# A change to a kernel

A Trainium2 kernel in raw Bass for eight cores. Each change is traced through the code before it is run; then its result is given, and at the end why.

## The inputs

From the reference program:

~~~python
kernel_name = 'mk_seq_postln_d1_jaxref_2048_fbcebd'
def setup_inputs(seed: int = 0):
    np.random.seed(seed)
    _w = jnp.asarray
    def _L0_attn_setup():
        import jax, jax.numpy as jnp
        import numpy as np
        D_MODEL = 2048
        N_HEADS = 16
        HEAD_DIM = D_MODEL // N_HEADS
        NEG_BIG = -1e+30
        key = jax.random.key(seed)
        ks = jax.random.split(key, 9)
        B, T = (2, 2048)
        s_in = 1.0 / np.sqrt(D_MODEL)
        s_hd = 1.0 / np.sqrt(D_MODEL)
        return {'q_input': jax.random.normal(ks[0], (B, T, D_MODEL), dtype=jnp.float32), 'Wq': jax.random.normal(ks[1], (D_MODEL, D_MODEL), dtype=jnp.float32) * s_in, 'bq': jnp.zeros((D_MODEL,), dtype=jnp.float32), 'Wk': jax.random.normal(ks[2], (HEAD_DIM, D_MODEL), dtype=jnp.float32) * s_in, 'bk': jnp.zeros((HEAD_DIM,), dtype=jnp.float32), 'Wv': jax.random.normal(ks[3], (HEAD_DIM, D_MODEL), dtype=jnp.float32) * s_in, 'bv': jnp.zeros((HEAD_DIM,), dtype=jnp.float32), 'Wo': jax.random.normal(ks[4], (D_MODEL, D_MODEL), dtype=jnp.float32) * s_hd, 'bo': jnp.zeros((D_MODEL,), dtype=jnp.float32)}
    _L0_attn_in = _L0_attn_setup()
    def _L0_ffn_setup():
        import jax, jax.numpy as jnp
        import numpy as np
        B, S, D, H = (4, 2048, 2048, 8192)
        def fwht(x):
            orig_shape = x.shape
            n = orig_shape[-1]
            x = x.reshape(-1, n)
            h = 1
            while h < n:
                xb = x.reshape(-1, n // (2 * h), 2, h)
                a = xb[:, :, 0, :]
                b = xb[:, :, 1, :]
                x = jnp.stack([a + b, a - b], axis=2).reshape(-1, n)
                h *= 2
            scale = jnp.asarray(1.0 / np.sqrt(n), dtype=x.dtype)
            return (x * scale).reshape(orig_shape)
        key = jax.random.key(seed)
        kx, k1, k2, k3 = jax.random.split(key, 4)
        x = jax.random.normal(kx, (B, S, D), dtype=jnp.float32)
        W1 = jax.random.normal(k1, (H, D), dtype=jnp.float32) * (1.0 / np.sqrt(D))
        W2 = jax.random.normal(k2, (D, H), dtype=jnp.float32) * (1.0 / np.sqrt(H))
        W3 = jax.random.normal(k3, (H, D), dtype=jnp.float32) * (1.0 / np.sqrt(D))
        return {'x': x, 'W1': W1, 'W2': W2, 'W3': W3}
    _L0_ffn_in = _L0_ffn_setup()
    _d = {
        "L0_attn_q_input": _L0_attn_in["q_input"],
        "L0_attn_Wq": _L0_attn_in["Wq"],
        "L0_attn_bq": _L0_attn_in["bq"],
        "L0_attn_Wk": _L0_attn_in["Wk"],
        "L0_attn_bk": _L0_attn_in["bk"],
        "L0_attn_Wv": _L0_attn_in["Wv"],
        "L0_attn_bv": _L0_attn_in["bv"],
        "L0_attn_Wo": _L0_attn_in["Wo"],
        "L0_attn_bo": _L0_attn_in["bo"],
        "L0_ffn_W1": _L0_ffn_in["W1"],
        "L0_ffn_W2": _L0_ffn_in["W2"],
        "L0_ffn_W3": _L0_ffn_in["W3"],
    }
    _x0 = _d["L0_attn_q_input"]
    _d["L0_attn_q_input"] = jax.random.normal(jax.random.fold_in(jax.random.key(seed), 1), (2, 4096, 2048), dtype=_x0.dtype)
    del _x0
    return _d
~~~

## The kernel

This version passes the check below. Parts that the changes do not touch are left out, as marked.

~~~python
import contextlib
import numpy as np
import ml_dtypes
import concourse.bass as bass
import concourse.mybir as mybir
from concourse.alu_op_type import AluOpType as ALU
from concourse.bass_utils import run_bass_kernel_spmd
F32 = mybir.dt.float32
BF16 = mybir.dt.bfloat16
U8 = mybir.dt.uint8
I32 = mybir.dt.int32
AF = mybir.ActivationFunctionType
AX = mybir.AxisListType
B, T, D, HN, HD, HF = 2, 4096, 2048, 16, 128, 8192
DC = D // 128
J = 8
NG = 4
SC = float(1.0 / np.sqrt(128.0))
FW = float(1.0 / np.sqrt(8192.0))
EPS_LN = 1.0e-5
SUM_LOW = float(np.float32(1e-20).view(np.int32))
SUM_HIGH = float(np.float32(1e20).view(np.int32))
def build_program():
    nc = bass.Bass("TRN2", target_bir_lowering=False)
    XBT = nc.dram_tensor("XBT", [D, T], BF16, kind="ExternalInput")
    XW = nc.dram_tensor("XW", [128, DC * 1536], BF16, kind="ExternalInput")
    XOWN = nc.dram_tensor("XOWN", [1024, D], F32, kind="ExternalInput")
    WQH = nc.dram_tensor("WQH", [12, 128, DC * 128], BF16, kind="ExternalInput")
    WKS = nc.dram_tensor("WKS", [128, DC * 128], BF16, kind="ExternalInput")
    WVS = nc.dram_tensor("WVS", [128, DC * 128], BF16, kind="ExternalInput")
    WOS = nc.dram_tensor("WOS", [4, 128, 16 * 512], BF16, kind="ExternalInput")
    W1S = nc.dram_tensor("W1S", [64, 128, DC * 128], BF16, kind="ExternalInput")
    W3S = nc.dram_tensor("W3S", [64, 128, DC * 128], BF16, kind="ExternalInput")
    W2S = nc.dram_tensor("W2S", [4, 32, 128, 1024], BF16, kind="ExternalInput")
    BQC = nc.dram_tensor("BQC", [128, 16], F32, kind="ExternalInput")
    BKC = nc.dram_tensor("BKC", [128, 1], F32, kind="ExternalInput")
    BVR = nc.dram_tensor("BVR", [128, 128], F32, kind="ExternalInput")
    BOR = nc.dram_tensor("BOR", [128, D], F32, kind="ExternalInput")
    CONSTI = nc.dram_tensor("CONSTI", [128, 256], BF16, kind="ExternalInput")
    MASKI = nc.dram_tensor("MASKI", [128, 128], BF16, kind="ExternalInput")
    EPSI = nc.dram_tensor("EPSI", [128, 2], F32, kind="ExternalInput")
    OUT = nc.dram_tensor("OUT", [J, 128, D], F32, kind="ExternalOutput")
    X1D = nc.dram_tensor("X1D", [J, 128, D], F32)
    stack = contextlib.ExitStack()
    with stack:
        ent = stack.enter_context
        def sem(name):
            return ent(nc.semaphore(name))
        GA = ent(nc.sbuf_tensor("GA", [128, 209920], U8))
        CB = ent(nc.sbuf_tensor("CB", [128, 256], BF16))
        BQ = ent(nc.sbuf_tensor("BQ", [128, 16], F32))
        BK = ent(nc.sbuf_tensor("BK", [128, 1], F32))
        BVB = ent(nc.sbuf_tensor("BVB", [128, 128], F32))
        RS = ent(nc.sbuf_tensor("RS", [128, 136], F32))
        BAD = ent(nc.sbuf_tensor("BAD", [128, 4], F32))
        BADB = ent(nc.sbuf_tensor("BADB", [128, 2], BF16))
        FLAG = ent(nc.sbuf_tensor("FLAG", [128, 1], I32))
        LNS = ent(nc.sbuf_tensor("LNS", [128, 256], F32))
        EPSB = ent(nc.sbuf_tensor("EPSB", [128, 2], F32))
        PS = ent(nc.psum_tensor("PS", [128, 4096], F32))
        pb = [PS[:, i * 512:i * 512 + 512] for i in range(8)]
        dCB = sem("dCB")
        dMask = sem("dMask")
        dBQ = sem("dBQ")
        dEPS = sem("dEPS")
        dBK = sem("dBK")
        dBV = sem("dBV")
        dBO = sem("dBO")
        dWK = sem("dWK")
        dWV = sem("dWV")
        dXW = [sem("dXW%d" % i) for i in range(16)]
        dWQH = [sem("dWQH%d" % i) for i in range(6)]
        dXTB = [sem("dXTB%d" % i) for i in range(3)]
        dR = [sem("dR%d" % i) for i in range(8)]
        dWO = [sem("dWO%d" % i) for i in range(4)]
        dAT = [sem("dAT%d" % i) for i in range(2)]
        dX1T = sem("dX1T")
        dW1 = [sem("dW1%d" % i) for i in range(3)]
        dW3 = [sem("dW3%d" % i) for i in range(3)]
        dX1W = sem("dX1W")
# ... lines 81 to 96 left out
        vQ = sem("vQ")
        vV = sem("vV")
        vWarm = sem("vWarm")
        vInit = sem("vInit")
# ... lines 101 to 138 left out
        vSet = sem("vSet")
        zStopped = sem("zStopped")
        zCleared = sem("zCleared")
        block = ent(nc.Block())
        GB = GA.bitcast(BF16)
        GF = GA.bitcast(F32)
        def vb(off, n):
            return GB[:, off // 2: off // 2 + n]
        def vf(off, n):
            return GF[:, off // 4: off // 4 + n]
        O_R = 0
        O_WO = 65536
        O_B = 131072
        O_C = 163840
        O_KT = 163840
        O_VP = 172032
        O_MASK = 180736
        O_PB = 181248
        O_AN = 191488
        O_SAFE = 193536
        O_BO = 197632
        O_XTM = 205824
        O_XTB = 0
        O_WK = 49152
        O_WQ = 57344
        O_XW = 81920
        R = vf(O_R, J * D)
        kT = vb(O_KT, 4096)
        VW = 136
        vP = vb(O_VP, 32 * VW)
        vP3 = vP.rearrange("p (s x) -> p s x", x=VW)
        maskP = vb(O_MASK, 128)
        NP = 10
        pbuf = [vb(O_PB + i * 1024, 512) for i in range(NP)]
        attn = [vb(O_AN + i * 1024, 512) for i in range(2)]
        bo = vf(O_BO, 2048)
        x1tm = vb(O_XTM, 2048)
        q5 = vb(O_B, DC * 1024).rearrange("p (k g x h) -> p k g x h", k=J, g=NG, h=4)
        q4r = vb(O_B, DC * 1024).rearrange("p (k g x) -> p k g x", k=J, g=NG)
        x1T4 = vb(O_B, DC * 1024).rearrange("p (k c x) -> p k c x", k=J, c=DC)
        woB = [vb(O_WO + i * 16384, 8192) for i in range(4)]
        wkB = vb(O_WK, 2048)
        wvB = vb(O_WK + 4096, 2048)
        xtb = [vb(O_XTB + i * 16384, 8192) for i in (1, 2, 0)]
        wqh = [vb(O_WQ + i * 4096, 2048) for i in range(6)]
        xw3 = vb(O_XW, DC * 1536).rearrange("p (c x) -> p c x", c=DC)
        w1b = [vb(O_C + i * 4096, 2048) for i in range(3)]
        w3b = [vb(O_C + 12288 + i * 4096, 2048) for i in range(3)]
        O_SIL = O_C + 24576
# ... lines 188 to 191 left out
        O_SPARE = O_SIL + 14336
# ... lines 193 to 198 left out
        O_HID = [(O_WO, O_R), (O_WO + 32768, O_R + 32768)]
        def hid_off(t, th):
            return O_HID[th][t // 32] + t % 32 * 1024
        def sum_off(i, th):
            return O_HID[th][0] + i * 2048
        def diff_off(i, th):
            if i > 0:
                return O_HID[th][1] + (i - 1) * 2048
            return O_SPARE if th == 0 else O_HID[0][1] + 15 * 2048
        def out_tile(m_at, th):
            i, r = m_at // 4, m_at % 4
            return (sum_off(i, th) if r < 2 else diff_off(i, th)) + r % 2 * 1024
        O_X1 = [O_B + k * 8192 for k in range(4)] + [O_WO + k * 8192 for k in range(4)]
        x1 = [vf(o, 2048) for o in O_X1]
        maskA = vb(O_SAFE, 128)
        negm = vb(O_SAFE + 256, 512)
        ones32 = vb(O_SAFE + 1280, 128)
        split = vb(O_SAFE + 1536, 128).rearrange("p (j i) -> p j i", j=4)
        maxima = vf(O_SAFE + 1792, 32).rearrange("p (j b) -> p j b", j=4)
        rest = vf(O_SAFE + 1920, 4)
        IDN = CB[:, 0:128]
        H128 = CB[:, 128:256]
        NU = J * NG
        def n_exp(k, g):
            return NG * 4 * (k * (k + 1) // 2) + g * 4 * (k + 1)
        tiles = [(k, g, it) for k in range(J) for g in range(NG) for it in range(4 * (k + 1))]
        NT = len(tiles)
        def score_bank(n):
            return (0, 1, 7)[n % 3]
        def p_tile(n):
            return pbuf[n % NP]
        def quarter_of(k, it):
            return max(0, it - 4 * k)
        def n_diag(k, g, it):
            return 4 * (k * NG + g) + it - 4 * k + 1
        def av_bank(u):
            return 2 + 2 * (u % 2)
        NL = 12
# ... lines 237 to 240 left out
        def use_of(n):
            t, th = units[n]
            return t if t < 64 - NL or th == 0 else t + NL
        def last_unit(use):
            return max(n for n in range(128) if use_of(n) == use)
        def g_bank(n):
            return (2, 4, 0, 6)[n % 4]
        LAG = 3
        UT = 2 * NG
        def turn_after(u):
            return n_exp(*divmod(u + 1, NG)) + (3, 4, 5, 5, 5, 5, 5, 5)[u]
        def kv_at(blk, v, i, safe):
            if safe:
                return -1
            t = 1 + 10 * (blk - 6) + 5 * v
            return t + (4 * i // 64 if v else 4 * i // 16)
        def o_from(k):
            return 26 + 78 * k
        def o_at(k, i):
            if k < J - 2:
                return o_from(k) + 70 * i // 64 + 2 * (i // 16)
            return o_from(k) + 74 * i // 32 + 2 * (i // 16) if i < 32 else NT
        def o_bank(k, oc):
            if k < J - 2:
                return 6
            return (6, 6, 6, 0)[oc] if k == J - 2 else (1, 7, 6, 0)[oc]
        def rstd_at(k):
            return o_from(k) + 78
        def norm_at(k):
            n = o_from(k) + 80
            while tiles[n][2] < 2 or tiles[n][2] >= 4 * tiles[n][0] - 3:
                n += 1
            return n
        def load_at(nn):
            k, g, it = tiles[nn]
            if k == 2 and it == 4:
                return 2 + g
            return 6 + g if k == 3 and g < 2 and it == 9 else None
        def bo_at(nn):
            k, g, it = tiles[nn]
            if k in (1, 2) and it == 1:
                return 4 * (k - 1) + g
            if k in (3, 4) and it in (1, 3, 5, 7) and 4 * (k - 3) + g < 6:
                return 8 + 4 * (4 * (k - 3) + g) + it // 2
            return None
        def q_bank(h):
            return 2 * h if h < 4 else 2 * (h % 2)
        def k_bank(blk):
            return 6 if blk >= 6 else 4 + 2 * (blk % 2)
        def v_bank(blk):
            return 6 if blk >= 6 else 5 + 2 * (blk % 2)
        def row_stats(k):
            return LNS[:, k * 32:k * 32 + 32]
        def d_bank(ps_, tt):
            return (0, 1, 6, 7)[tt] if ps_ % 2 else 2 + tt
        ACOLS = 640
        def pieces(k):
            return [(640, 2048)] if k < 7 else [(640, 1344), (1344, 2048)]
        def heads(t):
            return t.rearrange("p (h x) -> p h x", h=4)
        def tensor_program(e, safe):
            def mm(out, lhsT, rhs, start, stop, tp=None):
                if tp is None:
                    return e.matmul(out, lhsT, rhs, start=start, stop=stop,
                                    skip_group_check=True)
                return e.matmul(out, lhsT, rhs, start=start, stop=stop,
                                skip_group_check=True, tile_position=tp)
            def q_mm(h, c, w):
                for th in range(2):
                    m = mm(pb[q_bank(h) + th][:], w, xw3[:, c, th * 512:th * 512 + 512],
                           c == 0, c == DC - 1)
                if c == DC - 1:
                    m.then_inc(tQ, 1)
            def q_head(h):
                e.wait_ge(dWQH[(h - 4) % 6], 16 * ((h - 4) // 6 + 1))
                e.wait_ge(sQ, h - 3 if h < 6 else h - 1)
                e.wait_ge(vQ, h - 3 if h < 6 else h - 1)
                for c in range(DC):
                    q_mm(h, c, wqh[(h - 4) % 6][:, c * 128:c * 128 + 128])
            def k_mm(blk, c):
                m = mm(pb[k_bank(blk)][:], wkB[:, c * 128:c * 128 + 128],
                       xtb[blk % 3][:, c * 512:c * 512 + 512], c == 0, c == DC - 1)
                if c == DC - 1:
                    m.then_inc(tK, 1)
            def v_mm(blk, i):
                kt, c = i // 16, i % 16
                m = mm(pb[v_bank(blk)][:, kt * 128:kt * 128 + 128],
                       xtb[blk % 3][:, c * 512 + kt * 128:c * 512 + kt * 128 + 128],
                       wvB[:, c * 128:c * 128 + 128], c == 0, c == DC - 1)
                if i == 63:
                    m.then_inc(tV, 1)
            def kv_block(blk):
                if blk == 0:
                    e.wait_ge(dWK, 16)
                    e.wait_ge(dWV, 16)
                    e.wait_ge(sQ, 4)
                    e.wait_ge(vQ, 4)
                elif blk >= 2:
                    e.wait_ge(sK, blk - 1)
                    e.wait_ge(vV, blk - 1)
                e.wait_ge(dXTB[blk % 3], 16 * (blk // 3 + 1))
                for c in range(DC):
                    k_mm(blk, c)
                for i in range(64):
                    v_mm(blk, i)
            e.wait_ge(vWarm, 1)
            for i in range(6):
                mm(pb[0][:], pbuf[0][:, 0:128], pbuf[0], True, True)
            for c in range(DC - 2):
                e.wait_ge(dXW[c], 16)
                for h in range(4):
                    q_mm(h, c, xw3[:, c, 1024 + h * 128:1024 + h * 128 + 128])
            e.wait_ge(dXW[DC - 2], 16)
            e.wait_ge(dXW[DC - 1], 16)
            for h in range(4):
                for c in (DC - 2, DC - 1):
                    q_mm(h, c, xw3[:, c, 1024 + h * 128:1024 + h * 128 + 128])
            for h in (4, 5, 6):
# ... lines 359 to 367 left out
            def turn(u):
                e.wait_ge(vAN, u + 1)
                for j in range(4):
                    m = mm(pb[av_bank(u)][:, j * 128:j * 128 + 128],
                           attn[u % 2][:, j * 128:j * 128 + 128], IDN, True, True)
                m.then_inc(tAT, 1)
            def av(k, g, it):
                u = k * NG + g
                nn = n_exp(k, g) + it
                if it == 0 and u >= 2:
                    e.wait_ge(vAT if u - 2 < UT else vAN, u - 1)
                if it == 0 and g == 0:
                    e.wait_ge(vV, k + 1)
                q0 = quarter_of(k, it)
                if it < 4 * k:
                    e.wait_ge(sE, nn + 1)
                else:
                    e.wait_ge(pMask, n_diag(k, g, it))
                for j in range(q0, 4):
                    o = av_bank(u) * 512 + j * 256
                    m = mm(PS[:, o:o + 129], p_tile(nn)[:, j * 128:j * 128 + 128],
                           vP3[:, it, 0:129], it == 0 and j % 2 == 0, it == 4 * k + j)
                m.then_inc(tAV, 1)
            def o_mm(k, i):
                oc, h = i // 16, i % 16
                c = 4 * k + oc
                if i == 0 and k < 2:
                    e.wait_ge(vAT, NG * (k + 1))
                elif i == 0:
                    e.wait_ge(dAT[0], 32 * (k - 1))
                    e.wait_ge(dAT[1], 32 * (k - 1))
                if h == 0 and k == 0:
                    e.wait_ge(dWO[oc], 16)
                if h == 0 and c == 0:
                    e.wait_ge(vV, 8)
                elif h == 0 and c < 27:
                    e.wait_ge(vO, c)
                elif h == 0 and c < 30:
                    e.wait_ge(sE, NT)
                elif h == 0:
                    e.wait_ge(vO, c - 3)
                m = mm(pb[o_bank(k, oc)][:], q5[:, k, h // 4, :, h % 4],
                       woB[oc][:, h * 512:h * 512 + 512], h == 0, h == HN - 1)
                if h == HN - 1:
                    m.then_inc(tO, 1)
            def beside(nn):
                for blk in (6, 7):
                    for c in range(16):
                        if kv_at(blk, 0, c, safe) == nn:
                            if c == 0:
                                e.wait_ge(dXTB[blk % 3], 48)
                                if blk == 6:
                                    e.wait_ge(sK, 6)
                                else:
                                    e.wait_ge(vV, 7)
                            k_mm(blk, c)
                    for i in range(64):
                        if kv_at(blk, 1, i, safe) == nn:
                            if i == 0:
                                e.wait_ge(sK, blk + 1)
                            v_mm(blk, i)
                for k in range(J - 1):
                    for i in range(64):
                        if o_at(k, i) == nn:
                            o_mm(k, i)
            n_max = 0
            def maxima_of(k, g):
# ... lines 435 to 437 left out
                for j in range(4):
                    q = q4r[:, k, g, j * 128:j * 128 + 128]
                    for b in range(k + 1):
                        if n_max > 0:
                            e.wait_ge(vM, n_max)
                        if u > 0 and j == 0 and b == 0:
                            e.wait_ge(vSh, u)
                        m = mm(pb[bank][:], q, kT[:, b * 512:b * 512 + 512], True, b < k)
                        if b == k:
                            m = mm(pb[bank][:, j * 128:j * 128 + 128], maskA, IDN, False, True)
                        m.then_inc(tM, 1)
                        n_max += 1
                e.wait_ge(vSplit, u + 1)
                for j in range(4):
                    m = mm(pb[bank][0:32, j * 128:j * 128 + 128], split[:, j, :], IDN, True, True)
                m.then_inc(tSh, 1)
                e.wait_ge(vSh, u + 1)
            e.wait_ge(dCB, 16)
            e.wait_ge(vInit, 1)
            e.wait_ge(sQ, 16)
            e.wait_ge(vQ, 16)
            if safe:
                beside(-1)
                e.wait_ge(vSet, 1)
            for k in range(J):
                for g in range(NG):
                    u = k * NG + g
                    for it in range(4 * (k + 1)):
# ... lines 466 to 468 left out
                        if nn == 2:
                            e.wait_ge(vV, 6)
                        if nn >= 3:
                            e.wait_ge(sE, nn - 2)
# ... lines 473 to 494 left out
            def chain(n, w, bank):
                th = units[n][1]
                for c in range(DC):
                    m = mm(pb[bank][:], w[:, c * 128:c * 128 + 128],
                           x1T4[:, 4 * th:4 * th + 4, c, :], c == 0, c == DC - 1)
                return m
            def h128(n):
                e.wait_ge(vHM, n + 1)
                mm(pb[g_bank(n)][:], H128, hbuf[n % 2], True, True).then_inc(tH, 1)
            for n in range(128):
                if n == 0:
# ... lines 506 to 520 left out
            def down(ps_, i, tt):
                if (ps_, tt) == (7, 3):
                    down_part(ps_, i, tt, 0, 256, pb[7][:, 0:256])
                    down_part(ps_, i, tt, 256, 512, pb[2][:, 0:256])
                else:
                    down_part(ps_, i, tt, 0, 512, pb[d_bank(ps_, tt)][:])
            def down_part(ps_, i, tt, c0, c1, out):
# ... lines 528 to 531 left out
                if i == 0 and ps_ > 1:
                    e.wait_ge(vD, 4 * (ps_ - 2) + tt + 1 if c0 == 0 else 25)
                d = mm(out, vb(out_tile(i, th) + tt * 256, 128),
                       w2b[pair % NW2][:, i % 2 * 512 + c0:i % 2 * 512 + c1], i == 0, i == 63)
# ... lines 536 to 541 left out
            for ps_ in range(8):
                last = 24 if ps_ == 7 else 4
                if ps_ == 1:
                    e.wait_ge(sHid, 128)
                if ps_ == 4 and not safe:
                    e.wait_ge(vFlag, 1)
                for i in range(64 - last):
                    for tt in range(4):
                        down(ps_, i, tt)
                    if ps_ == 0 and i == 7:
                        h128(127)
                    if ps_ == 3 and i == 32 and not safe:
                        e.wait_ge(vBad, 6)
                        e.wait_ge(vD, 12)
                        mm(pb[2][:, 0:1], H128, BADB[:, 0:1], True, True).then_inc(tBad, 1)
                for tt in range(4 if ps_ < 7 else 3):
                    for i in range(64 - last, 64):
                        down(ps_, i, tt)
            for i in range(64 - last, 64):
                down_part(7, i, 3, 0, 256, pb[7][:, 0:256])
            for i in range(64 - last, 64):
                down_part(7, i, 3, 256, 512, pb[2][:, 0:256])
            if not safe:
                with e.If(is_bad(e)):
                    restart(e)
                    tensor_program(e, True)
        def vector_program(e, safe):
            e.memset(vf(O_PB, 256), 0.0).then_inc(vWarm, 1)
            e.memset(vP3[:, :, 128:129], 1.0).then_inc(vInit, 1)
            def q_out(h):
                e.wait_ge(tQ, h + 1)
                e.tensor_scalar_add(q5[:, 4:8, h // 4, :, h % 4], heads(pb[q_bank(h) + 1]),
                                    BQ[:, h:h + 1]).then_inc(vQ, 1)
            def v_out(blk):
                e.wait_ge(tV, blk + 1)
                e.tensor_add(vP3[:, 4 * blk:4 * blk + 4, 0:128], heads(pb[v_bank(blk)]),
                             BVB[:].unsqueeze(1).to_broadcast([128, 4, 128])).then_inc(vV, 1)
            e.wait_ge(dBQ, 16)
            for h in range(7):
                q_out(h)
            e.wait_ge(dBV, 16)
            for blk in range(4):
                v_out(blk)
                q_out(7 + blk)
            q_out(11)
            v_out(4)
# ... lines 588 to 590 left out
            def divide(u):
# ... lines 592 to 601 left out
                elif u >= UT + 2:
                    e.wait_ge(dAT[u % 2], 16 * ((u - UT) // 2))
                e.tensor_mul(heads(attn[u % 2]), ps[:, :, 0:128],
                             rec.unsqueeze(2).to_broadcast([128, 4, 128])).then_inc(vAN, 1)
            def turned(u):
                k, g = u // NG, u % NG
                e.wait_ge(tAT, u + 1)
                e.tensor_copy(q4r[:, k, g, :], pb[av_bank(u)][:]).then_inc(vAT, 1)
            def o_out(k, oc):
                r = R[:, k * 2048 + oc * 512:k * 2048 + oc * 512 + 512]
                st = row_stats(k)
                e.wait_ge(pBO, 4 * k + oc + 1)
                e.wait_ge(tO, 4 * k + oc + 1)
                e.tensor_add(r, pb[o_bank(k, oc)][:], r).then_inc(vO, 1)
                e.wait_ge(vO, 4 * k + oc + 1)
                e.bn_stats(st[:, oc * 6:oc * 6 + 6], r).then_inc(vBN, 1)
                if oc == 3:
                    e.wait_ge(vBN, 4 * k + 4)
                    e.bn_aggr(st[:, 24:26], st[:, 0:24]).then_inc(vAggr, 1)
            def norm(k):
                st = row_stats(k)
                e.wait_ge(sRs, k + 1)
                e.wait_ge(dX1T, 16 * k)
                e.tensor_scalar(x1tm, R[:, k * 2048:k * 2048 + 2048], st[:, 24:25], st[:, 27:28],
                                op0=ALU.subtract, op1=ALU.mult).then_inc(vNM, 1)
            def beside(nn):
                for blk in (6, 7):
                    if kv_at(blk, 1, 63, safe) == nn:
                        v_out(blk)
                for k in range(J - 1):
                    for oc in range(4):
                        if o_at(k, 16 * oc + 15) == nn:
                            o_out(k, oc)
                    if k < J - 2 and norm_at(k) == nn:
                        norm(k)
            n_max = n_steps = 0
            def maxima_of(k, g):
# ... lines 639 to 641 left out
                for j in range(4):
                    for b in range(k + 1):
                        e.wait_ge(tM, n_max + 1)
                        w = 512 if b < k else 128 * j + 128
                        e.tensor_reduce(maxima[:, j, b:b + 1], pb[bank][:, 0:w], axis=AX.X,
                                        op=ALU.max).then_inc(vM, 1)
                        n_max += 1
                e.wait_ge(vM, n_max)
                e.tensor_reduce(rest, maxima[:, :, 0:k + 1], axis=AX.X, op=ALU.max)
                e.drain()
                e.tensor_scalar(rest, rest, -1e29, -1.0, op0=ALU.max, op1=ALU.mult)
                e.drain()
                for i in range(3):
# ... lines 655 to 661 left out
                e.tensor_copy(negm[0:32, :], pb[bank][0:32, :]).then_inc(vSh, 1)
            if safe:
                for blk in (6, 7):
                    v_out(blk)
                e.wait_ge(dMask, 16)
                e.tensor_scalar(maskA, maskP, 1.0, 1e30, op0=ALU.subtract, op1=ALU.mult)
                e.memset(ones32, 1.0)
                e.memset(vb(O_SAFE + 1536, 128), 0.0)
                e.drain().then_inc(vSet, 1)
            for k in range(J):
# ... lines 672 to 690 left out
            if not safe:
# ... lines 692 to 695 left out
                sums = RS.bitcast(I32)[:, 0:128]
                e.tensor_reduce(BAD[:, 0:1], sums, axis=AX.X, op=ALU.max).then_inc(vBad, 1)
                e.tensor_reduce(BAD[:, 1:2], sums, axis=AX.X, op=ALU.min).then_inc(vBad, 1)
                e.wait_ge(vBad, 3)
# ... lines 700 to 703 left out
            def residual(k):
                st = row_stats(k)
                r = R[:, k * 2048:k * 2048 + 2048]
                e.wait_ge(vNM, k + 1)
                e.tensor_scalar(r, r, st[:, 24:25], st[:, 27:28],
                                op0=ALU.subtract, op1=ALU.mult).then_inc(vX1, 1)
            done = 0
            def eight(i, th, q):
# ... lines 712 to 714 left out
                X = bfX.rearrange("p (t x) -> p t x", t=8)
                Xp = bfX.rearrange("p (a b x) -> p a b x", a=2, b=2)
                Yp = bfY.rearrange("p (a b x) -> p a b x", a=2, b=2)
                Y = bfY.rearrange("p (t x) -> p t x", t=8)
                if q == 0:
                    e.wait_ge(sHid, max(units.index((8 * i + t, th)) for t in range(8)) + 1)
                if done > 0:
                    e.wait_ge(vBf, done)
# ... lines 723 to 731 left out
            def four(h, j, th):
                nonlocal done
                v = vb(O_HID[th][h], 16384).rearrange("p (a j x) -> p a j x", a=4, j=8)[:, :, j, :]
                X = bfX.rearrange("p (a x) -> p a x", a=4)
# ... lines 736 to 744 left out
            def two(i, th):
                nonlocal done
                a = vb(sum_off(i, th), 1024)
                b = vb(O_HID[th][1] + i * 2048, 1024)
                e.wait_ge(vBf, done)
                if 16 * th + i > 0:
                    e.wait_ge(vLast, 16 * th + i)
                e.tensor_sub(vb(diff_off(i, th), 1024), a, b).then_inc(vBf, 1)
                e.tensor_add(a, a, b).then_inc(vLast, 1)
                done += 1
# ... lines 755 to 783 left out
            def add_stats(ps_, tt, c0, c1, ps, nth, into):
                k, dq = 4 * (ps_ // 4) + tt, ps_ % 4
                r = x1[k][:, dq * 512 + c0:dq * 512 + c1]
                e.tensor_add(r, ps, r).then_inc(vD, 1)
                e.wait_ge(vD, nth)
                e.bn_stats(into, r).then_inc(vBN2, 1)
            def stats2(k, i):
                return row_stats(k if k < 7 else 0)[:, 6 * i:6 * i + 6]
# ... lines 792 to 806 left out
            def normalise(k):
                st = row_stats(k)
                all_stats = st[:, 0:24] if k < 7 else row_stats(0)[:, 0:30]
                e.wait_ge(vBN2, 16 * (k // 4) + 12 + k % 4 + 1 + (k == 7))
                e.bn_aggr(st[:, 24:26], all_stats).then_inc(vAggr2, 1)
                e.wait_ge(vAggr2, k + 1)
                e.tensor_scalar_mul(st[:, 28:29], st[:, 24:25], -1.0).then_inc(vNeg2, 1)
                e.wait_ge(sRs2, k + 1)
                for c0, c1 in pieces(k):
                    x = x1[k][:, c0:c1]
                    e.tensor_scalar(x, x, st[:, 24:25], st[:, 27:28],
                                    op0=ALU.subtract, op1=ALU.mult).then_inc(vNM2, 1)
# ... lines 819 to 849 left out
        def scalar_program(e, safe):
            def q_out(h):
                e.wait_ge(tQ, h + 1)
                e.activation(q5[:, 0:4, h // 4, :, h % 4], heads(pb[q_bank(h)]), AF.Identity,
                             bias=BQ[:, h:h + 1]).then_inc(sQ, 1)
            def k_out(blk):
                e.wait_ge(tK, blk + 1)
                e.activation(kT[:, blk * 512:blk * 512 + 512], pb[k_bank(blk)][:], AF.Identity,
                             bias=BK[:]).then_inc(sK, 1)
            e.wait_ge(vWarm, 1)
            e.activation(pbuf[1][:, 0:2], pbuf[0][:, 0:2], AF.Identity)
            e.wait_ge(dBQ, 16)
            for h in range(7):
# ... lines 863 to 874 left out
            def rstd(k):
                st = row_stats(k)
                e.wait_ge(vAggr, k + 1)
                e.activation(st[:, 26:27], st[:, 25:26], AF.Ln, bias=EPSB[:, 1:2]).then_inc(sLn, 1)
                e.wait_ge(sLn, k + 1)
                e.activation(st[:, 27:28], st[:, 26:27], AF.Exp, scale=-0.5).then_inc(sRs, 1)
            e.wait_ge(dEPS, 16)
            if safe:
                k_out(6)
                k_out(7)
            for k in range(J):
                for g in range(NG):
                    u = k * NG + g
                    for it in range(4 * (k + 1)):
                        nn = n_exp(k, g) + it
                        c0 = 128 * quarter_of(k, it)
                        e.wait_ge(tQK, nn + 1)
                        if nn >= NP:
                            e.wait_ge(tAV, nn - NP + 1)
                        e.activation(p_tile(nn)[:, c0:512], pb[score_bank(nn)][:, c0:512], AF.Exp,
                                     scale=SC).then_inc(sE, 1)
                        for blk in (6, 7):
                            if kv_at(blk, 0, 15, safe) == nn:
                                k_out(blk)
                        for kn in range(J - 2):
                            if rstd_at(kn) == nn:
                                rstd(kn)
            rstd(6)
            rstd(7)
            def hid_out(n):
                t, th = units[n]
                e.wait_ge(tH, n + 1)
                if (t, th) == (32, 0):
                    e.wait_ge(dX1W, 128)
                e.activation(vb(hid_off(t, th), 512), pb[g_bank(n)][:], AF.Identity,
                             scale=FW).then_inc(sHid, 1)
# ... lines 911 to 933 left out
            def last_half():
                for k in range(4, 8):
                    normalise(k)
                e.wait_ge(dOUTL, 16 * 8)
            hid_out(127)
            for k in range(4):
                normalise(k)
            if safe:
                last_half()
            else:
                with e.If(is_bad(e)):
                    last_half()
                    restart(e)
                    scalar_program(e, True)
                with e.Else():
                    last_half()
        def gpsimd_program(e, safe):
            e.wait_ge(dXW[8], 16)
            e.dma_start(BQ[:], BQC[:]).then_inc(dBQ, 16)
            e.dma_start(BK[:], BKC[:]).then_inc(dBK, 16)
            e.dma_start(BVB[:], BVR[:]).then_inc(dBV, 16)
            e.dma_start(maskP, MASKI[:]).then_inc(dMask, 16)
            e.dma_start(EPSB[:], EPSI[:]).then_inc(dEPS, 16)
            e.dma_start(CB[:], CONSTI[:]).then_inc(dCB, 16)
            e.wait_ge(dXW[12], 16)
            for h in range(4, 16):
                if h >= 7:
                    e.wait_ge(tQ, h - 3)
                e.dma_start(wqh[(h - 4) % 6], WQH[h - 4]).then_inc(dWQH[(h - 4) % 6], 16)
            e.dma_start(bo, BOR[:]).then_inc(dBO, 16)
            e.wait_ge(dBO, 16)
            def r_load(k):
                e.dma_start(R[:, k * 2048:k * 2048 + 2048],
                            XOWN[k * 128:k * 128 + 128, :]).then_inc(dR[k], 16)
# ... lines 968 to 996 left out
            for k in range(4, 8):
                e.dma_start(x1[k], X1D[k]).then_inc(dX1R, 16)
            if not safe:
                with e.If(is_bad(e)):
                    restart(e)
                    gpsimd_program(e, True)
        def sync_program(e, safe):
            for c in range(DC):
                e.dma_start(xw3[:, c, :], XW[:, c * 1536:c * 1536 + 1536]).then_inc(dXW[c], 16)
            e.dma_start(wkB, WKS[:]).then_inc(dWK, 16)
            e.dma_start(wvB, WVS[:]).then_inc(dWV, 16)
            for blk in range(8):
                if blk >= 3:
                    e.wait_ge(tV, blk - 2)
                src = XBT.rearrange("(c p) s -> p c s", p=128)[:, :, blk * 512:blk * 512 + 512]
                e.dma_start(xtb[blk % 3].rearrange("p (c s) -> p c s", c=16), src
                            ).then_inc(dXTB[blk % 3], 16)
            for u in range(UT, NU):
                e.wait_ge(vAN, u + 1)
                e.dma_start_transpose(q4r[:, u // NG, u % NG, :].rearrange("p (j x) -> p j x", j=4),
                                      attn[u % 2]).then_inc(dAT[u % 2], 16)
                for k in range(J - 2):
                    if n_exp(*divmod(u + 1, NG)) <= norm_at(k) < n_exp(*divmod(u + 2, NG)):
                        e.wait_ge(vNM, k + 1)
                        e.dma_start_transpose(x1T4[:, k], x1tm).then_inc(dX1T, 16)
            def w_load(use):
                e.dma_start(w1b[use % 3], W1S[wuse[use]]).then_inc(dW1[use % 3], 16)
                e.dma_start(w3b[use % 3], W3S[wuse[use]]).then_inc(dW3[use % 3], 16)
# ... lines 1025 to 1032 left out
            def w2_load(pair):
                dq, mp = (pair // 32) % 4, pair % 32
                e.dma_start(w2b[pair % NW2], W2S[dq, mp]).then_inc(dW2[pair % NW2], 16)
# ... lines 1036 to 1051 left out
            def store(k):
                for i, (c0, c1) in enumerate(pieces(k)):
                    e.wait_ge(vNM2, k + i + 1)
                    e.dma_start(OUT[k][:, c0:c1], x1[k][:, c0:c1]).then_inc(dOUTR, 16)
# ... lines 1056 to 1061 left out
            def last_quarter():
                for pair in range(192, 256):
                    e.wait_ge(tW2, pair - NW2 + 1)
                    w2_load(pair)
                for k in range(4, 8):
                    store(k)
                e.wait_ge(dOUTR, 16 * 9)
            if safe:
                last_quarter()
            else:
                with e.If(is_bad(e)):
                    last_quarter()
                    restart(e)
                    sync_program(e, True)
                with e.Else():
                    last_quarter()
        def restart(e):
            e.drain().then_inc(zStopped, 1)
            if e is nc.gpsimd:
                e.wait_ge(zStopped, 5)
                e.sem_clear(range(dCB.num, zStopped.num))
                e.sem_inc(zCleared, 1)
            e.wait_ge(zCleared, 1)
        def is_bad(e):
            e.wait_ge(vFlag, 1)
            return e.value_load(FLAG[0:1, 0:1])
        def tensor(e):
            tensor_program(e, False)
        def vector(e):
            vector_program(e, False)
        def scalar(e):
            scalar_program(e, False)
        def gpsimd(e):
            gpsimd_program(e, False)
        def sync(e):
            sync_program(e, False)
# ... lines 1098 to 1103 left out
def _host_inputs(inputs):
# ... lines 1105 to 1110 left out
    Wv = np.asarray(inputs["L0_attn_Wv"], f32)
    bv = np.asarray(inputs["L0_attn_bv"], f32)
    Wo = np.asarray(inputs["L0_attn_Wo"], f32)
    bo = np.asarray(inputs["L0_attn_bo"], f32)
# ... lines 1115 to 1117 left out
    C = np.ascontiguousarray
    bfc = ml_dtypes.bfloat16
    WQS = C(Wq[:512].reshape(512, 16, 128).transpose(2, 1, 0)).astype(bfc)
    WQH = C(Wq[512:].reshape(12, 128, 16, 128).transpose(0, 3, 2, 1)).reshape(12, 128, 2048).astype(bfc)
    WOS = C(Wo.reshape(4, 512, 16, 128).transpose(0, 3, 2, 1)).reshape(4, 128, 16 * 512).astype(bfc)
    WKS = C(Wk.reshape(128, 16, 128).transpose(2, 1, 0)).reshape(128, 16 * 128).astype(bfc)
    WVS = C(Wv.reshape(128, 16, 128).transpose(2, 1, 0)).reshape(128, 16 * 128).astype(bfc)
    W1S = C(W1.reshape(64, 128, 16, 128).transpose(0, 3, 2, 1)).reshape(64, 128, 2048).astype(bfc)
    W3S = C(W3.reshape(64, 128, 16, 128).transpose(0, 3, 2, 1)).reshape(64, 128, 2048).astype(bfc)
    m_of = [4 * (i // 8) + 2 * (i // 4 % 2) + i % 2 + 32 * (i // 2 % 2) for i in range(64)]
    W2S = C(W2.reshape(4, 512, 64, 128)[:, :, m_of].reshape(4, 512, 32, 2, 128)
            .transpose(0, 2, 4, 3, 1)).reshape(4, 32, 128, 1024).astype(bfc)
    BQCa = C(bq.reshape(16, 128).T)
    BKCa = C(bk.reshape(128, 1))
    BVRa = C(np.broadcast_to(bv, (128, 128)))
    BORa = C(np.broadcast_to(bo, (128, D)))
    bf = ml_dtypes.bfloat16
    CONST = np.zeros((128, 256), dtype=bf)
    CONST[:, 0:128] = np.eye(128, dtype=bf)
    def hadamard(n):
        M = np.array([[1.0]], dtype=np.float32)
        while M.shape[0] < n:
            M = np.block([[M, M], [M, -M]])
        return M
# ... lines 1142 to 1145 left out
    for core in range(8):
        b, r = core // 4, core % 4
        xb = x[b]
        xbT = C(xb.T).astype(bfc)
        xown = C(xb.reshape(8, 4, 4, 32, D)[:, :, r].reshape(1024, D))
        xTown = C(xown.reshape(1024, 16, 128).transpose(2, 1, 0)).astype(bfc)
        XWa = C(np.concatenate([xTown, WQS], axis=2)).reshape(128, 16 * 1536)
        sp = np.arange(128)[:, None]
        tp = np.arange(32)[None, :]
        maskP = np.repeat(np.where(sp >= r * 32 + tp, 0.0, 1.0).astype(bfc), 4, axis=1)
        eps = EPSIv.copy()
        eps[0:4, 0] = 1.0 if r == 0 else 0.0
        in_maps.append({
            "XBT": xbT, "XW": XWa, "XOWN": xown,
            "WQH": WQH, "WKS": WKS, "WVS": WVS, "WOS": WOS,
            "W1S": W1S, "W3S": W3S, "W2S": W2S,
            "BQC": BQCa, "BKC": BKCa, "BVR": BVRa, "BOR": BORa,
            "CONSTI": CONST, "MASKI": maskP,
            "EPSI": eps,
        })
    return in_maps
def kernel(**inputs):
    in_maps = _host_inputs(inputs)
    nc = build_program()
    res = run_bass_kernel_spmd(nc, in_maps, core_ids=list(range(8)))
    out = np.empty((B, T, D), dtype=np.float32)
    for core in range(8):
        b, r = core // 4, core % 4
        o = np.asarray(res.results[core]["OUT"])
        out[b].reshape(8, 4, 4, 32, D)[:, :, r] = o.reshape(8, 4, 32, D)
    return out
~~~

## The check

Each version is built for the chip and then run in the instruction-level simulator with its race detector on. The run must end, and the outputs must be finite and agree with the reference within bounds. A version can fail by a data race, a semaphore race, a deadlock, NaN or inf, wrong values, a read of memory that it has not written, or a refusal by the build. The simulator fills memory that was never written with NaN and refuses most reads of bytes that still belong to an earlier tile.

## Change 1, to the kernel above

~~~diff
--- before.py
+++ after.py
@@ -34,7 +34,7 @@
     W2S = nc.dram_tensor("W2S", [4, 32, 128, 1024], BF16, kind="ExternalInput")
     BQC = nc.dram_tensor("BQC", [128, 16], F32, kind="ExternalInput")
     BKC = nc.dram_tensor("BKC", [128, 1], F32, kind="ExternalInput")
-    BVR = nc.dram_tensor("BVR", [128, 128], F32, kind="ExternalInput")
+    BVC = nc.dram_tensor("BVC", [128, 1], F32, kind="ExternalInput")
     BOR = nc.dram_tensor("BOR", [128, D], F32, kind="ExternalInput")
     CONSTI = nc.dram_tensor("CONSTI", [128, 256], BF16, kind="ExternalInput")
     MASKI = nc.dram_tensor("MASKI", [128, 128], BF16, kind="ExternalInput")
@@ -50,7 +50,7 @@
         CB = ent(nc.sbuf_tensor("CB", [128, 256], BF16))
         BQ = ent(nc.sbuf_tensor("BQ", [128, 16], F32))
         BK = ent(nc.sbuf_tensor("BK", [128, 1], F32))
-        BVB = ent(nc.sbuf_tensor("BVB", [128, 128], F32))
+        BV = ent(nc.sbuf_tensor("BV", [128, 1], F32))
         RS = ent(nc.sbuf_tensor("RS", [128, 136], F32))
         BAD = ent(nc.sbuf_tensor("BAD", [128, 4], F32))
         BADB = ent(nc.sbuf_tensor("BADB", [128, 2], BF16))
@@ -68,6 +68,7 @@
         dBO = sem("dBO")
         dWK = sem("dWK")
         dWV = sem("dWV")
+        dVT = [sem("dVT%d" % i) for i in range(2)]
         dXW = [sem("dXW%d" % i) for i in range(16)]
         dWQH = [sem("dWQH%d" % i) for i in range(6)]
         dXTB = [sem("dXTB%d" % i) for i in range(3)]
@@ -170,6 +171,7 @@
         maskP = vb(O_MASK, 128)
         NP = 10
         pbuf = [vb(O_PB + i * 1024, 512) for i in range(NP)]
+        vT = [pbuf[2 + i] for i in range(5)] + [vb(O_SAFE + 2048 + i * 1024, 512) for i in (0, 1, 0)]
         attn = [vb(O_AN + i * 1024, 512) for i in range(2)]
         bo = vf(O_BO, 2048)
         x1tm = vb(O_XTM, 2048)
@@ -253,7 +255,7 @@
             if safe:
                 return -1
             t = 1 + 10 * (blk - 6) + 5 * v
-            return t + (4 * i // 64 if v else 4 * i // 16)
+            return t + 4 * i // 16
         def o_from(k):
             return 26 + 78 * k
         def o_at(k, i):
@@ -322,12 +324,10 @@
                        xtb[blk % 3][:, c * 512:c * 512 + 512], c == 0, c == DC - 1)
                 if c == DC - 1:
                     m.then_inc(tK, 1)
-            def v_mm(blk, i):
-                kt, c = i // 16, i % 16
-                m = mm(pb[v_bank(blk)][:, kt * 128:kt * 128 + 128],
-                       xtb[blk % 3][:, c * 512 + kt * 128:c * 512 + kt * 128 + 128],
-                       wvB[:, c * 128:c * 128 + 128], c == 0, c == DC - 1)
-                if i == 63:
+            def v_mm(blk, c):
+                m = mm(pb[v_bank(blk)][:], wvB[:, c * 128:c * 128 + 128],
+                       xtb[blk % 3][:, c * 512:c * 512 + 512], c == 0, c == DC - 1)
+                if c == DC - 1:
                     m.then_inc(tV, 1)
             def kv_block(blk):
                 if blk == 0:
@@ -341,8 +341,8 @@
                 e.wait_ge(dXTB[blk % 3], 16 * (blk // 3 + 1))
                 for c in range(DC):
                     k_mm(blk, c)
-                for i in range(64):
-                    v_mm(blk, i)
+                for c in range(DC):
+                    v_mm(blk, c)
             e.wait_ge(vWarm, 1)
             for i in range(6):
                 mm(pb[0][:], pbuf[0][:, 0:128], pbuf[0], True, True)
@@ -376,8 +376,8 @@
                 nn = n_exp(k, g) + it
                 if it == 0 and u >= 2:
                     e.wait_ge(vAT if u - 2 < UT else vAN, u - 1)
-                if it == 0 and g == 0:
-                    e.wait_ge(vV, k + 1)
+                if it == 0 and g == 0 and k in (0, 5):
+                    e.wait_ge(dVT[k // 5], 16 * (5 if k == 0 else 3))
                 q0 = quarter_of(k, it)
                 if it < 4 * k:
                     e.wait_ge(sE, nn + 1)
@@ -421,7 +421,7 @@
                                 else:
                                     e.wait_ge(vV, 7)
                             k_mm(blk, c)
-                    for i in range(64):
+                    for i in range(16):
                         if kv_at(blk, 1, i, safe) == nn:
                             if i == 0:
                                 e.wait_ge(sK, blk + 1)
@@ -574,8 +574,9 @@
                                     BQ[:, h:h + 1]).then_inc(vQ, 1)
             def v_out(blk):
                 e.wait_ge(tV, blk + 1)
-                e.tensor_add(vP3[:, 4 * blk:4 * blk + 4, 0:128], heads(pb[v_bank(blk)]),
-                             BVB[:].unsqueeze(1).to_broadcast([128, 4, 128])).then_inc(vV, 1)
+                if blk == 7:
+                    e.wait_ge(dVT[1], 16)
+                e.tensor_scalar_add(vT[blk], pb[v_bank(blk)][:], BV[:]).then_inc(vV, 1)
             e.wait_ge(dBQ, 16)
             for h in range(7):
                 q_out(h)
@@ -626,7 +627,7 @@
                                 op0=ALU.subtract, op1=ALU.mult).then_inc(vNM, 1)
             def beside(nn):
                 for blk in (6, 7):
-                    if kv_at(blk, 1, 63, safe) == nn:
+                    if kv_at(blk, 1, 15, safe) == nn:
                         v_out(blk)
                 for k in range(J - 1):
                     for oc in range(4):
@@ -889,6 +890,8 @@
                         nn = n_exp(k, g) + it
                         c0 = 128 * quarter_of(k, it)
                         e.wait_ge(tQK, nn + 1)
+                        if nn == 2:
+                            e.wait_ge(dVT[0], 16 * 5)
                         if nn >= NP:
                             e.wait_ge(tAV, nn - NP + 1)
                         e.activation(p_tile(nn)[:, c0:512], pb[score_bank(nn)][:, c0:512], AF.Exp,
@@ -951,7 +954,7 @@
             e.wait_ge(dXW[8], 16)
             e.dma_start(BQ[:], BQC[:]).then_inc(dBQ, 16)
             e.dma_start(BK[:], BKC[:]).then_inc(dBK, 16)
-            e.dma_start(BVB[:], BVR[:]).then_inc(dBV, 16)
+            e.dma_start(BV[:], BVC[:]).then_inc(dBV, 16)
             e.dma_start(maskP, MASKI[:]).then_inc(dMask, 16)
             e.dma_start(EPSB[:], EPSI[:]).then_inc(dEPS, 16)
             e.dma_start(CB[:], CONSTI[:]).then_inc(dCB, 16)
@@ -1005,12 +1008,22 @@
                 e.dma_start(xw3[:, c, :], XW[:, c * 1536:c * 1536 + 1536]).then_inc(dXW[c], 16)
             e.dma_start(wkB, WKS[:]).then_inc(dWK, 16)
             e.dma_start(wvB, WVS[:]).then_inc(dWV, 16)
+            def turn_values(blk):
+                e.wait_ge(vV, blk + 1)
+                if blk == 7:
+                    e.wait_ge(dVT[1], 32)
+                e.dma_start_transpose(vP3[:, 4 * blk:4 * blk + 4, 0:128], vT[blk]
+                                      ).then_inc(dVT[blk // 5], 16)
             for blk in range(8):
                 if blk >= 3:
                     e.wait_ge(tV, blk - 2)
                 src = XBT.rearrange("(c p) s -> p c s", p=128)[:, :, blk * 512:blk * 512 + 512]
                 e.dma_start(xtb[blk % 3].rearrange("p (c s) -> p c s", c=16), src
                             ).then_inc(dXTB[blk % 3], 16)
+                if blk >= 3:
+                    turn_values(blk - 3)
+            for blk in (5, 6, 7):
+                turn_values(blk)
             for u in range(UT, NU):
                 e.wait_ge(vAN, u + 1)
                 e.dma_start_transpose(q4r[:, u // NG, u % NG, :].rearrange("p (j x) -> p j x", j=4),
@@ -1079,6 +1092,7 @@
             e.drain().then_inc(zStopped, 1)
             if e is nc.gpsimd:
                 e.wait_ge(zStopped, 5)
+                e.dma_reset(range(dCB.num, zStopped.num))
                 e.sem_clear(range(dCB.num, zStopped.num))
                 e.sem_inc(zCleared, 1)
             e.wait_ge(zCleared, 1)
@@ -1129,7 +1143,7 @@
             .transpose(0, 2, 4, 3, 1)).reshape(4, 32, 128, 1024).astype(bfc)
     BQCa = C(bq.reshape(16, 128).T)
     BKCa = C(bk.reshape(128, 1))
-    BVRa = C(np.broadcast_to(bv, (128, 128)))
+    BVCa = C(bv.reshape(128, 1))
     BORa = C(np.broadcast_to(bo, (128, D)))
     bf = ml_dtypes.bfloat16
     CONST = np.zeros((128, 256), dtype=bf)
@@ -1159,7 +1173,7 @@
             "XBT": xbT, "XW": XWa, "XOWN": xown,
             "WQH": WQH, "WKS": WKS, "WVS": WVS, "WOS": WOS,
             "W1S": W1S, "W3S": W3S, "W2S": W2S,
-            "BQC": BQCa, "BKC": BKCa, "BVR": BVRa, "BOR": BORa,
+            "BQC": BQCa, "BKC": BKCa, "BVC": BVCa, "BOR": BORa,
             "CONSTI": CONST, "MASKI": maskP,
             "EPSI": eps,
         })
~~~

### Trace

1. Hunks in order.
- `BVC` [128,1] replaces `BVR`, and `BV` replaces `BVB`; the host side matches (`BVCa`).
- New semaphores `dVT[0..1]`.
- New `vT`: `pbuf[2..6]` for blocks 0 to 4, and `O_SAFE+2048+{0,1024,0}` for 5, 6, 7.
- `kv_at` spreads 16 value matmuls over 4 turns.
- `v_mm` produces a [head dim, keys] tile of 512 columns.
- `av` drops `vV` and waits on `dVT` at k=0 and k=5.
- `v_out` writes `vT` with a `dVT[1]` wait at block 7; `beside` loops are resized.
- The Exp at nn==2 waits `dVT[0]` 80.
- Sync gains `turn_values`, and `restart` gains `dma_reset`.

2. Shapes and layout. `WVS` is [p, c*128+h], so `wvB[:, c*128:...]` as stationary gives M = head dim and contracts over p. The moving operand is `xtb` chunk c, 512 keys. The result is [h, key], 512 fp32, which is one bank. `BV` is indexed by h, so a [128,1] per-partition bias is right. The transpose sends key tile kt to `vP3[:, 4*blk+kt, 0:128]`, with partitions as keys and columns as h. This is the layout that `av` needs. The start flag is c==0 and the stop c==15 over the whole bank, which is sound.

3. Operand rules. VectorE reads fp32 PSUM and writes bf16 SBUF, which is legal. The transpose is 2-byte, has 128 partitions, writes SBUF and is issued from SP, as the Trainium skill's DMA page wants. That page also lists 32-byte SBUF alignment. `O_VP` = 172032 is 5376*32, and a block step of 4*272 = 1088 is 34*32, so each DMA starts aligned. The inner tile step of 272 is 16 mod 32, so tiles 1 and 3 of each block start 16 bytes off. Whether the rule covers each tile or only the operand start is not stated. This stays a possible refusal, not a shown one.

4. Space. `O_SAFE` = 193536. Its old contents end at +1936. `vT[5]` is 195584 to 196608, and `vT[6]` is 196608 to 197632, which is exactly `O_BO`. `attn` ends at 193536. No overlap appears.

5. Can an Exp overwrite `pbuf[2..6]` while a transpose reads it? Exp nn=0 and 1 write tiles 0 and 1. Exp nn=2 waits `dVT[0] >= 80`, and exactly five transposes (0 to 4) raise that semaphore, 16 each. The total needs all five landed. Tiles 3 to 6 follow on the strict FIFO. The warm-up memset touches `pbuf[0]`, and the scalar warm-up writes `pbuf[1]`. Closed by the full count.

6. Does `av` read values before they land? For k=0 to 4 the tiles reach it = 19, which is block 4; the k=0 wait for 80 covers them. For k=5 block 5 is needed, and `dVT[1] >= 48` demands blocks 5, 6 and 7. k=6 and 7 follow in order. The ones column is covered by `vInit`, waited before the loop.

7. PSUM banks after the lost `vV` waits. Block 5's values use bank 7, first reused by score n=2, and `if nn == 2: e.wait_ge(vV, 6)` remains. Block 6 K and V both use bank 6; V waits `sK` 7, K of block 7 waits `vV` 7, V of block 7 waits `sK` 8, and the first output projection waits `vV` 8. All still hold, since `v_out` reads the bank and then increments `vV`.

8. Deadlock? Sync at blk=3 waits `tV` 1, loads block 3, waits `vV` 1, transposes block 0. At blk=4 it waits `tV` 2, loads, waits `vV` 2. At blk=7 it waits `tV` 5 and then `vV` 5. VectorE's `v_out(0..4)` need `tV`, the `q_out` calls ahead of them, and `dBQ` and `dBV`, which gpsimd issues early. Exp nn=2 needs transpose 4, which needs no Exp. `kv_at(6,1,15)` = 9 and `kv_at(7,1,15)` = 19, so `vV` 8 comes at turn 19 in k=1, long before `av` at k=5. The later u=8 transpose waits behind that without a cycle.

9. Reuse of the staging tile by block 7. `vT[5]` and `vT[7]` are the same bytes. `v_out(7)` does `e.wait_ge(dVT[1], 16)` and then overwrites them. Which increments can reach 16? `turn_values(5)` waits `vV` 6 and issues with +16 on `dVT[1]`. `turn_values(6)` has no wait but `vV` 7, and issues with +16 on the same `dVT[1]`, because `blk // 5` is 1 for both. Is transpose 6 held until 5 completes? The `dVT[1]` wait in `turn_values` is only under `blk == 7`. Does `v_out(6)` hold it? `v_out(6)` waits `tV` 7 and no `dVT`; it uses the other staging tile. Does any engine feeding `tV` 7 wait `dVT[1]`? TensorE reaches turn 9 with `vV` 6, `sE` and `dVT[0]` 80 only; the scalar wait is `dVT[0]` too.

10. So transposes 5 and 6 can be in flight together. The Trainium skill's DMA page says a semaphore counts up to 16 engines finishing independently, that two DMAs in flight sharing one semaphore can meet a wait by a mixture, and that completion is not FIFO per issuing engine. The value 16 can then be part of 5 and part of 6, while `v_out(7)` overwrites bytes that transpose 5 still reads. The distance in time (turn 9 to turn 19) is not an ordering edge.

11. The other `dVT[1]` waits. `turn_values(7)` waits 32 with only 5 and 6 issued, a full total. `av` waits 48, again a total. Neither is ambiguous. Compare `divide`: u=10 waits `dAT[0]` 16 before it lets `vAN` 11 release the next transpose on `dAT[0]`, so one is in flight per semaphore. `dVT[1]` lacks that.

12. Restart. `dVT` lies between `dCB` and `zStopped`, so the clear includes it. `dma_reset` lies in the bad branch; its rules are not shown. Lines of `gpsimd_program` and `sync_program` are partly left out.

13. Forecast. The wait of 16 in `v_out(7)` can be met by increments of two outstanding transposes, on any schedule as far as order edges go. A checker of semaphore ordering should report it first, with the tile overwrite as its consequence. The 16-byte offset of the odd tiles remains a smaller risk of refusal.

Verdict before the run: it fails with a semaphore race (chance of passing: 17 in 100).

### Result

The version was refused by the build.

~~~text
AssertionError: DMA transpose output [[104960, 128], [136, 4], [1, 128]] ([step, size] per dimension) must address, in order, exactly what the instruction writes: on each of 128 partitions, 4 run(s) of 128 consecutive elements, one per 128 source columns. Each run starts 128 elements after the one before: the output's middle step rounded toward 0 to a multiple of 16, or 0 with no middle dimension or one of size 1. A contiguous [128, 4, 128] output always matches.
  line 1116, in build_program: block.sync(sync)
  line 1111, in sync: sync_program(e, False)
  line 1024, in sync_program: turn_values(blk - 3)
  line 1015, in turn_values: e.dma_start_transpose(vP3[:, 4 * blk:4 * blk + 4, 0:128], vT[blk]
~~~

## Trying a fix

The message refuses the output of `turn_values`: 4 runs of 128 elements at step 136, while the instruction starts its runs at 136 rounded down to a multiple of 16, which is 128. The 136 is `VW`, unchanged; the new `dma_start_transpose` into `vP3` made it a fault. Step 3 saw the odd step but left it as a question of bytes. A repair needs a step that is a multiple of 16 and leaves column 128 for the ones: 144. `vP` then takes 32*144*2 = 9216 bytes and ends at 181248, exactly `O_PB`, over the mask at 180736. The mask moves to 256 bytes added to `GA`, out of the 508 that `BV` saves against `BVB`. Steps 9 and 10 hold too: transpose 6 must wait for transpose 5's count.

~~~diff
--- before.py
+++ after.py
@@ -47,5 +47,5 @@
         def sem(name):
             return ent(nc.semaphore(name))
-        GA = ent(nc.sbuf_tensor("GA", [128, 209920], U8))
+        GA = ent(nc.sbuf_tensor("GA", [128, 210176], U8))
         CB = ent(nc.sbuf_tensor("CB", [128, 256], BF16))
         BQ = ent(nc.sbuf_tensor("BQ", [128, 16], F32))
@@ -154,5 +154,5 @@
         O_KT = 163840
         O_VP = 172032
-        O_MASK = 180736
+        O_MASK = 209920
         O_PB = 181248
         O_AN = 191488
@@ -166,5 +166,5 @@
         R = vf(O_R, J * D)
         kT = vb(O_KT, 4096)
-        VW = 136
+        VW = 144
         vP = vb(O_VP, 32 * VW)
         vP3 = vP.rearrange("p (s x) -> p s x", x=VW)
@@ -1011,6 +1011,6 @@
             def turn_values(blk):
                 e.wait_ge(vV, blk + 1)
-                if blk == 7:
-                    e.wait_ge(dVT[1], 32)
+                if blk >= 6:
+                    e.wait_ge(dVT[1], 16 * (blk - 5))
                 e.dma_start_transpose(vP3[:, 4 * blk:4 * blk + 4, 0:128], vT[blk]
                                       ).then_inc(dVT[blk // 5], 16)
~~~

At step 144 the four runs match, and every run starts on 32 bytes, since 288 is 9*32. `GA` grows by 256 bytes, less than `BV` freed. The wider `vP` stays inside `w3b[1]`'s old overlap, so likely the existing waits cover it. With transpose 6 issued after count 16, the wait in `v_out(7)` is unambiguous, and no cycle arises. Left-out uses of the mask and `dma_reset` remain the main risks. Chance of passing: 80 in 100.

The patched version passed the check.

The pass confirms that the builder accepts a step of 144 and that the moved mask and the longer `GA` fit. The patch cures the refusal. Its wait for transpose 5 was not tested alone, so the shared `dVT[1]` is never shown to fail, and the patched version was not run on a chip. It gives up the overlap of transposes 5 and 6. The forecast's cover for the wider `vP` was a guess at left-out waits.

## Why change 1 failed

The rule comes from the build message: a DMA transpose spaces its runs by the output's middle step only where that step is a multiple of 16 elements, and the builder refuses a view that says otherwise. Before the change `vP3` was filled by VectorE's `tensor_add`, which wrote the padded view at its own step, so the pitch needed no such multiple.

On a chip. The build refuses this version, so no program exists and nothing reaches a chip.

The trace in hindsight. Step 2 is the false step that met the refusal: "The transpose sends key tile kt to `vP3[:, 4*blk+kt, 0:128]`". It assumed that the instruction honours any middle step.

Step 3 came close. It computed the 272-byte step as 16 mod 32 and noted tiles 1 and 3 off by 16 bytes, but left it as "a possible refusal, not a shown one". Step 13 then ranked it as "a smaller risk". For 2-byte data the 16 elements are the same 32 bytes. A build check comes before any simulated ordering, so this doubt deserved more weight.

Steps 9 to 11 reason correctly about the shared `dVT[1]`: the increment of transpose 6 was ordered neither after the wait for 16 nor after the increments of transpose 5. The refusal stopped the version before any run could show that fault, so step 13's forecast that a checker of semaphore ordering "should report it first" is false, and so is the verdict's kind of failure. In the patched version transpose 6 is issued after transpose 5's full count, so its increment is ordered after those that the wait counts.

One list in step 9 is too short: TensorE does not reach turn 9 on `vV` 6, `sE` and `dVT[0]` 80 "only", since `beside` also waits for `dXTB`, `sK` 6 and `sK` 7 before the values of block 6, and the `av` calls of k=0 wait for `pMask`. None of these is a wait on `dVT[1]`, so the step's conclusion stands.

To carry over. When a change sends a DMA transpose into a padded multi-tile view, check that the middle step in elements is a multiple of 16 for 2-byte data, not only that the start is aligned. A pitch that suited compute-engine writes may not suit the transpose.
